# A change to a kernel

A Trainium2 kernel in raw Bass. Each change is traced through the code before it is run; then its result is given, and at the end why.

## The inputs

From the reference program:

~~~python
kernel_name = 'mk_decoder_postln_d2_seqx_r4_91c077'
~~~

The reference program's inputs, by name, type and shape:

~~~text
x: float32 [8, 256, 512]
ctx_2048: float32 [8, 256, 512]
mask_BxSxS2_ff0: float32 [8, 256, 256]
L0_attn_Wq: float32 [512, 2048]
L0_attn_Wk: float32 [512, 1024]
L0_attn_Wv: float32 [512, 1024]
L0_attn_Wg: float32 [512, 8]
L0_attn_Wc: float32 [2048, 512]
L0_attn_bc: float32 [512]
L0_ffn_w_router: float32 [512, 128]
L0_ffn_w_gate: float32 [512, 2048]
L0_ffn_w_up: float32 [512, 2048]
L0_ffn_w_down: float32 [256, 512]
L0_ffn_amplitudes: float32 [128, 8, 2]
L0_ffn_expert_scale: float32 [128]
L0_ffn_shared_w_gate: float32 [512, 512]
L0_ffn_shared_w_up: float32 [512, 512]
L0_ffn_shared_w_down: float32 [512, 512]
L1_attn_Wq: float32 [512, 512]
L1_attn_Wk: float32 [128, 512]
L1_attn_Wv: float32 [128, 512]
L1_attn_memory: float32 [128, 128]
L1_attn_memory_norm: float32 [128, 1]
L1_attn_memory_weight: float32 [1]
L1_xattn_wq: float32 [512, 512]
L1_xattn_bq: float32 [512]
L1_xattn_wk: float32 [512, 512]
L1_xattn_bk: float32 [512]
L1_xattn_wv: float32 [512, 512]
L1_xattn_bv: float32 [512]
L1_xattn_wo: float32 [512, 512]
L1_xattn_bo: float32 [512]
L1_ffn_router_w: float32 [8, 512]
L1_ffn_down_w: float32 [8, 16, 512]
L1_ffn_up_w: float32 [8, 512, 16]
~~~

## The kernel

This version passes the check below. Parts that the changes do not touch are left out, as marked.

~~~python
from contextlib import ExitStack
import numpy as np
import concourse.bass as bass
from concourse import mybir
F32 = mybir.dt.float32
F32R = mybir.dt.float32r
BF16 = mybir.dt.bfloat16
I32 = mybir.dt.int32
ALU = mybir.AluOpType
ACTF = mybir.ActivationFunctionType
AX = mybir.AxisListType
NT = 16
NP = 4
KC = 4
MAGIC = 12582912.0
NEG = -1.0e30
class Queue:
    def __init__(self, sem):
        self.sem, self.n, self.ops, self.seen, self.last = sem, 0, [], {}, None
    def wait(self, *tokens):
        for t in tokens:
            if t is None:
                continue
            sem, value = t
            if self.seen.get(sem.name, 0) < value:
                self.seen[sem.name] = value
                self.ops.append(["wait", (sem, value), {}, None])
    def put(self, name, *a, **k):
        self.ops.append([name, a, k, None])
        self.last = self.ops[-1]
    def mark(self):
        if self.last is None:
            return None
        if self.last[3] is None:
            self.n += 1
            self.last[3] = (self.sem, 1, self.n)
        return (self.sem, self.last[3][2])
    def step(self):
        t = self.mark()
        self.wait(t)
        return t
    def replay(self, calls, eng):
        for name, a, k, inc in self.ops:
# ... lines 44 to 47 left out
            if inc is not None:
                i.then_inc(inc[0], inc[1])
class Banks:
    def __init__(self, pe):
# ... lines 52 to 58 stand in the diff
        return b
    def give(self, b, n, *tokens):
        self.clock += 1
        for i in range(b, b + n):
            self.busy[i], self.free[i], self.age[i] = False, tokens, self.clock
def decoder(nc, d, out):
    ctx = ExitStack()
    with ctx:
        sems = [0]
        def sem(name):
            return ctx.enter_context(nc.semaphore(name))
        PE, ACT, DVE, POOL, SP = (Queue(sem(n)) for n in ("s_pe", "s_act", "s_dve", "s_pool", "s_sp"))
        QS = (PE, ACT, DVE, POOL)
        PS = ctx.enter_context(nc.psum_tensor("PS", [128, 8, 512], F32))
        banks = Banks(PE)
        def load(dst, src, after=()):
            SP.wait(*after)
            sems[0] += 1
            s = sem(f"s_d{sems[0]}")
            SP.put("dma", dst, src)
            SP.last[3] = (s, 16, 16)
            return (s, 16)
        def tensor(stack, name, shape, dt=F32):
            return stack.enter_context(nc.sbuf_tensor(name, shape, dt))
        def fence():
            marks = [q.mark() for q in QS]
            for q in (*QS, SP):
                q.wait(*[m for m in marks if m is not None and not (q is not SP and m[0].name == q.sem.name)])
            return marks
        xN = tensor(ctx, "xN", [128, NT, 512])
        soB = tensor(ctx, "soB", [128, 512])
        sw = tensor(ctx, "sw", [128, 4])
        so = tensor(ctx, "so", [128, 4])
        idF = tensor(ctx, "idF", [128, 128])
        onesF = tensor(ctx, "onesF", [128, 128])
        idB = tensor(ctx, "idB", [128, 128], BF16)
        onesel = tensor(ctx, "onesel", [128, 4, 32])
        st = tensor(ctx, "st", [128, 4, 6])
# ... lines 97 to 101 left out
        tx = [None] * NT
# ... lines 103 to 113 left out
        def split(dh, dl, src, *after, lo=None):
# ... lines 115 to 118 left out
            q.wait(th, *after)
            q.put("tensor_tensor", dl, src, dh.bitcast(F32), ALU.subtract)
            return th, q.mark()
        def mm3(o, s, m, first, last, pick_s, pick_m):
            sh, sl = s
            mh, ml = m
            for i, (a, b) in enumerate(((sh, mh), (sh, ml), (sl, mh))):
                PE.put("matmul", o, pick_s(a), pick_m(b), start=first and i == 0, stop=last and i == 2)
        def norm_parts(tiles):
            n = len(tiles)
            def stats():
                for i, t in enumerate(tiles):
                    DVE.wait(tx[t])
# ... lines 132 to 161 left out
        def norm(tiles, *after):
            DVE.wait(*after)
            a, b, c, e = norm_parts(tiles)
            a()
            b()
            c()
            e(DVE)
        def norm_fins(pairs_of):
            parts, last = {}, [None]
            def first(j):
                tiles = pairs_of(j)
                if tiles:
                    parts[j] = norm_parts(tiles)
                    DVE.wait(last[0])
                    parts[j][0]()
            def then(i):
                def f(j):
                    if j in parts:
                        parts[j][i]()
# ... lines 181 to 185 left out
        def add_to_x(t, src, *after):
            DVE.wait(tx[t], *after)
            DVE.put("tensor_tensor", xN[:, t, :], src, xN[:, t, :], ALU.add)
            tx[t] = DVE.mark()
            return tx[t]
        def turn(tiles, kc):
            b = banks.take()
            PE.wait(t_const)
            for i, t in enumerate(tiles):
                PE.wait(tx[t])
                PE.put("transpose", PS[:, b, i * 128:(i + 1) * 128], xN[:, t, kc * 128:(kc + 1) * 128], idF[:, :])
            return b, PE.mark()
        def turn_split(p, tX, XH, XL):
            toks = []
            for kc in range(KC):
                b, t = turn(range(4 * p, 4 * p + 4), kc)
                c = slice(512 * p, 512 * p + 512)
                th, tl = split(XH[:, kc, c], XL[:, kc, c], PS[:, b, :], t)
# ... lines 204 to 210 stand in the diff
            for j in range(J):
                base = 8 * j
                for i, f in enumerate(prep(j)):
                    at(base - 15 + min(i, 6), 5 + i, f)
                for u, o in enumerate((0, 1, 2, 2, 3, 4, 5, 5)):
                    at(base - 8 + o, 0, s1, j, u)
                at(base - 2, 0, rows, j)
# ... lines 218 to 224 stand in the diff
                for _, _, f, a in sorted(acts[slot], key=lambda x: (x[0], x[1])):
                    f(*a)
        keyed, row_room = {}, []
        def sends(key, pairs, *after):
            SP.wait(*after)
            if key not in keyed:
                keyed[key] = [sem("s_k%d" % len(keyed)), 0]
# ... lines 232 to 237 left out
        def add_pool(t, cols, src, *after):
            POOL.wait(tx[t], *after)
            POOL.put("tensor_tensor", xN[:, t, cols], src, xN[:, t, cols], ALU.add)
            tx[t] = POOL.mark()
            return tx[t]
        def turn_batch(j, XH, XL, *after):
            toks = []
            for c in (0, 2):
                b = banks.take()
                PE.wait(t_const, tx[2 * j], tx[2 * j + 1])
# ... lines 248 to 253 left out
                th, tl = split(XH[:, c:c + 2, :], XL[:, c:c + 2, :], PS[:, b, :].rearrange("p (a n) -> p a n", a=2),
# ... lines 255 to 258 left out
        def stack_q(key, z, QH, QL, *after):
            return sends(key, [(z[32 * r:32 * r + 32, :, :].rearrange("r (m i) t -> r i m t", i=4)[:, i, :, :].bitcast(F32),
                                s[32 * i:32 * i + 32, :, :].bitcast(F32))
                               for r, s in enumerate((QH, QH, QL)) for i in range(4)], *after)
        def maxima(key, M, mh, ml, z, t, *after):
# ... lines 264 to 270 left out
            th = ACT.mark()
            DVE.wait(th, *after)
            DVE.put("scalar_tensor_tensor", out=ml[:, :], in0=PS[0:16, b, 0:256], scalar=-1.0, in1=mh[:, :].bitcast(F32),
                    op0=ALU.mult, op1=ALU.subtract)
            tl = DVE.mark()
            banks.give(b, 1, tl)
            r = nc.dram_tensor("rows%d" % len(row_room), (2, 16, 256), F32, kind="Internal").ap()
# ... lines 278 to 280 left out
        def finish32(bd, nT, dT, rc, oN, *after):
# ... lines 282 to 293 left out
            tp = PE.mark()
            DVE.wait(tp, *after)
# ... lines 296 to 298 left out
            banks.give(b1, 1, t)
            for q in (0, 1):
                DVE.put("tensor_tensor", oN[:, q, :, :], PS[:, b + q, :].rearrange("p (h c) -> p h c", h=16),
# ... lines 302 to 383 stand in the diff
            gQK, gV, gC = W("gQK", [128, KC, 384]), W("gV", [128, KC, 256]), W("gC", [128, 2, 512])
            QKH, QKL = W("QKH", [128, KC, 384], F32R), W("QKL", [128, KC, 384], F32R)
            VH, VL = W("VH", [128, KC, 256], F32R), W("VL", [128, KC, 256], F32R)
            CH, CL = W("CH", [128, 2, 512], F32R), W("CL", [128, 2, 512], F32R)
            V = W("V", [128, NT, 2, 130])
            qk = W("qk", [128, 3, 512])
            A = W("A", [128, 2, 3, 128])
            E = W("E", [128, 2, 384])
# ... lines 392 to 400 left out
            xst = [V[:, 0:8, :, :].rearrange("p a b c -> p (a b c)")[:, 0:2048].rearrange("p (k n) -> p k n", k=4),
                   V[:, 8:16, :, :].rearrange("p a b c -> p (a b c)")[:, 0:2048].rearrange("p (k n) -> p k n", k=4)]
            tX = [None] * NP
# ... lines 404 to 433 left out
            for t in range(NT):
                PE.wait(*tX[t // 4])
# ... lines 436 to 453 left out
            DVE.wait(*tX[2], *tX[3])
# ... lines 455 to 688 left out
                def loads():
                    T["V", j] = sends(("cV", z), [(V[z][:, :, :], d["c"][:, 2 * j:2 * j + 2, :])], T.get(("pv", j - 3)))
                    for c in (0, 1):
                        T["kr", c] = sends(("ckr", c), [(kr[c][32 * r:32 * r + 32, :, :],
                                                        d["cS"][:, 8 * c:8 * c + 8, 256 * j:256 * j + 256])
                                                       for r in range(3)], *tkr[c])
# ... lines 695 to 725 left out
            def rows(j):
                T["m", j], T["r", j] = maxima(("cr", 0), M[j % 2], mh, ml, qs[j % 3], T["s", j], T.get(("r", j - 1)),
                                              T.get(("st", j - 3)))
# ... lines 729 to 768 left out
            def fin(j):
                T["f", j] = finish32(T["den"], nT, dT, rc, oN, T["n", j], T.get(("f", j - 1)), T.get(("x", j - 1)))
                for q in (0, 1):
                    T["x", j] = add_pool(2 * j + q, slice(0, 512), oN[:, q, :, :].rearrange("p h c -> p (h c)"), DVE.mark())
# ... lines 773 to 989 left out
        with ExitStack() as ph:
# ... lines 991 to 1012 left out
            zk = nc.dram_tensor("zk", (8, 2, 128, 256), F32, kind="Internal").ap()
# ... lines 1014 to 1123 left out
            def s1(j, u):
# ... lines 1125 to 1131 left out
                DVE.wait(PE.mark(), T.get(("m", j - 2)))
# ... lines 1133 to 1136 left out
            def rows(j):
                T["m", j], T["r", j] = maxima(("ar", 0), M[j % 2], mh, ml,
                                              qs[j % 3][:, :, :, :].rearrange("p h a t -> p (h a) t"), T["s", j],
                                              T.get(("r", j - 1)), T.get(("st", j - 3)))
            def stt(j, u):
# ... lines 1142 to 1150 left out
                ACT.wait(t, T.get(("pt", n - 6)), tw[1])
# ... lines 1152 to 1154 left out
            def pv(j, g):
                b = banks.take()
                n = 8 * j + 4 * g
                PE.wait(T["e", n + 3], T["V", j // 2])
# ... lines 1159 to 1166 left out
                ACT.wait(t, T.get(("f", j - 1)))
# ... lines 1168 to 1170 left out
            def fin(j):
# ... lines 1172 to 1181 left out
                DVE.wait(T["f", j], T.get(("x", j - 1)))
# ... lines 1183 to 1190 left out
                for q in (0, 1):
                    T["x", j] = add_pool(2 * bt + q, slice(256 * mp, 256 * mp + 256),
                                         oN[:, q, :, :, :].rearrange("p a h c -> p (a h c)"), t)
# ... lines 1194 to 1256 stand in the diff
                for c in range(KC):
# ... lines 1258 to 1412 stand in the diff
            wst, ust = W("fst", [128, KC, 136]), W("ust", [128, 512])
            WH, WL = W("fWH", [128, KC, 136], F32R), W("fWL", [128, KC, 136], F32R)
            UH, UL = W("UH", [128, 512], F32R), W("UL", [128, 512], F32R)
# ... lines 1416 to 1422 left out
            tX = [None] * NP
# ... lines 1424 to 1436 left out
            for p in range(NP):
# ... lines 1438 to 1440 left out
                PE.wait(*tw, *tX[p])
# ... lines 1442 to 1488 left out
                ACT.wait(tm)
# ... lines 1490 to 1495 left out
                for i in range(4):
                    b = banks.take()
                    PE.wait(th, tl, *tu_)
# ... lines 1499 to 1504 left out
                SP.wait(DVE.mark())
# ... lines 1506 to 1513 left out
            SP.wait(*[gates[("o", p)] for p in range(NP)])
        block = ctx.enter_context(nc.Block())
        @block.tensor
        def _(e):
            PE.replay({"matmul": e.matmul, "transpose": e.transpose}, e)
        @block.scalar
        def _(e):
            ACT.replay({"activation": e.activation}, e)
        @block.vector
        def _(e):
# ... lines 1524 to 1529 left out
        def _(e):
# ... lines 1531 to 1533 left out
        def _(e):
            SP.replay({"dma": e.dma_start}, e)
def kernel(**inputs):
# ... lines 1537 to 1541 left out
    tiles = lambda m: m.reshape(-1, 128, m.shape[-1]).transpose(1, 0, 2)
    x, c = a["x"].reshape(2048, 512), a["ctx_2048"].reshape(2048, 512)
    wq, wk, wv, wc = (a["L0_attn_" + n] for n in ("Wq", "Wk", "Wv", "Wc"))
    lay = {
# ... lines 1546 to 1551 stand in the diff
        "Wc": _np.stack([tiles(wc[256 * g:256 * g + 256, :]) for g in range(8)]),
        "Wg": tiles(a["L0_attn_Wg"]), "bc": a["L0_attn_bc"],
        "wr": tiles(a["L0_ffn_w_router"]),
        "gu": _np.stack([tiles(_np.concatenate([a["L0_ffn_w_gate"][:, 256 * k:256 * k + 256],
# ... lines 1556 to 1561 left out
        "xwk": tiles(a["L1_xattn_wk"].T), "xwv": tiles(a["L1_xattn_wv"].T),
        "xwq": tiles(a["L1_xattn_wq"]), "xwo": tiles(a["L1_xattn_wo"]),
# ... lines 1564 to 1578 left out
~~~

## The check

Each version is built for the chip and then run in the instruction-level simulator with its race detector on. The run must end, and the outputs must be finite and agree with the reference within bounds. A version can fail by a data race, a semaphore race, a deadlock, NaN or inf, wrong values, a read of memory that it has not written, or a refusal by the build. The simulator fills memory that was never written with NaN and refuses most reads of bytes that still belong to an earlier tile.

## Change 1, to the kernel above

~~~diff
--- before.py
+++ after.py
@@ -52,7 +52,7 @@
         self.pe, self.busy, self.free, self.age, self.clock = pe, [False] * 8, [()] * 8, list(range(-8, 0)), 0
     def take(self, n=1):
         starts = [b for b in range(0, 8, n) if not any(self.busy[b:b + n])]
-        b = min(starts, key=lambda s: max(self.age[s:s + n]))
+        b = min(starts, key=lambda s: (n == 1 and not self.busy[s ^ 1], max(self.age[s:s + n])))
         for i in range(b, b + n):
             self.busy[i] = True
             self.pe.wait(*self.free[i])
@@ -204,7 +204,7 @@
                 banks.give(b, 1, tl)
                 toks += [th, tl]
             tX[p] = toks
-        def drive(J, prep, s1, rows, st, pv, pv_at, fins):
+        def drive(J, prep, s1, rows, st, pv, pv_at, fins, pv_lag=2):
             acts = {}
             def at(slot, order, f, *a):
                 acts.setdefault(slot, []).append((order, len(acts), f, a))
@@ -218,7 +218,7 @@
                 for u in range(8):
                     at(base + u, 1, st, j, u)
                 for g, u in enumerate(pv_at):
-                    at(base + u + 2, 2, pv, j, g)
+                    at(base + u + pv_lag, 2, pv, j, g)
                 for lag, f in fins:
                     at(base + 7 + lag, 4, f, j)
             for slot in sorted(acts):
@@ -302,82 +302,6 @@
                         rc[:, q, :, :].broadcast_to([128, 16, 32]), ALU.mult)
             banks.give(b, 2, DVE.mark())
             return tp
-        def attention(units, mode, sc, Pb, Tb, nmb, mxb, evac):
-            causal = mode == "causal"
-            W = 384 if causal else 512
-            if causal:
-                rows = [(h + 2 * q, h, 0 if q == 0 else 128, 128 if q == 0 else 256) for q in (0, 1) for h in (0, 1)]
-            else:
-                rows = [(2 * a + c, a, 256 * c, 256) for a in (0, 1) for c in (0, 1)]
-            free_p, free_t = [None] * len(Pb), [None] * len(Tb)
-            hist = []
-            group = [None]
-            def scores(u, i):
-                b = banks.take(2)
-                PE.wait(*u["after"])
-                u["scores"](b)
-                t = PE.mark()
-                mx, nm, pb = mxb[i % len(mxb)], nmb[i % len(nmb)], Pb[i % len(Pb)]
-                src = PS[:, b:b + 2, :]
-                DVE.wait(t, free_p[i % len(Pb)])
-                if u.get("mask") is not None:
-                    u["mask"](b, mx)
-                elif causal:
-                    DVE.put("tensor_reduce", mx[:, 0:2], src[:, :, 0:128], AX.X, ALU.max)
-                    DVE.put("tensor_reduce", mx[:, 2:4], src[:, :, 128:384], AX.X, ALU.max)
-                else:
-                    DVE.put("tensor_reduce", mx[:, 0:4], src.rearrange("p a (c k) -> p (a c) k", c=2), AX.X, ALU.max)
-                DVE.step()
-                DVE.put("tensor_scalar", nm[:, :], mx[:, :], -sc, None, ALU.mult)
-                tn = DVE.mark()
-                ACT.wait(tn, free_p[i % len(Pb)])
-                for r, a, c0, w in rows:
-                    ACT.put("activation", pb[:, a, c0:c0 + w], src[:, a, c0:c0 + w], ACTF.Exp,
-                            bias=nm[:, r:r + 1], scale=sc)
-                te = ACT.mark()
-                banks.give(b, 2, te)
-                return te
-            def turns(i, te):
-                pb, tb = Pb[i % len(Pb)], Tb[i % len(Tb)]
-                b = banks.take(2)
-                PE.wait(te)
-                for a in (0, 1):
-                    for c in range(W // 128):
-                        PE.put("transpose", PS[:, b + a, 128 * c:128 * c + 128], pb[:, a, 128 * c:128 * c + 128], idF[:, :])
-                tt = PE.mark()
-                free_p[i % len(Pb)] = tt
-                q = evac(i)
-                q.wait(tt, free_t[i % len(Tb)])
-                if q is ACT:
-                    q.put("activation", tb[:, :, 0:W], PS[:, b:b + 2, 0:W], ACTF.Copy)
-                else:
-                    q.put("tensor_copy", tb[:, :, 0:W], PS[:, b:b + 2, 0:W])
-                tc = q.mark()
-                banks.give(b, 2, tc)
-                return tc
-            def values(u, i, tc):
-                tb = Tb[i % len(Tb)]
-                if u["first"]:
-                    group[0] = banks.take()
-                b = group[0]
-                PE.wait(tc)
-                for a, q, o, blocks in u["values"]:
-                    for n, (c, v) in enumerate(blocks):
-                        PE.put("matmul", PS[:, b, o:o + v.shape[1]], tb[:, a, c:c + 128], v,
-                               start=n == 0, stop=n == len(blocks) - 1)
-                tp = PE.mark()
-                free_t[i % len(Tb)] = tp
-                if u["last"] is not None:
-                    banks.give(b, 1, u["last"](b, tp))
-            n = len(units)
-            te, tc = [None] * n, [None] * n
-            for i in range(n + 2):
-                if i < n:
-                    te[i] = scores(units[i], i)
-                if 1 <= i <= n:
-                    tc[i - 1] = turns(i - 1, te[i - 1])
-                if i >= 2:
-                    values(units[i - 2], i - 2, tc[i - 2])
         with ExitStack() as ph:
             W = lambda name, shape, dt=F32: tensor(ph, name, shape, dt)
             XH, XL = W("aXH", [128, KC, 2048], F32R), W("aXL", [128, KC, 2048], F32R)
@@ -1194,63 +1118,36 @@
             n1, n2, n3, n4 = norm_fins(lambda j: (j - 1, j) if j % 2 else None)
             drive(16, prep, s1, rows, stt, pv, (3, 7), ((3, fin), (5, n1), (6, n2), (7, n3), (7, n4)))
             fence()
-        with ExitStack() as ph:
-            W = lambda name, shape, dt=F32: tensor(ph, name, shape, dt)
-            XH, XL = W("dXH", [128, KC, 2048], F32R), W("dXL", [128, KC, 2048], F32R)
-            wst = [W(f"xst{i}", [128, KC, 512]) for i in range(2)]
-            WKH, WKL = W("WKH", [128, KC, 512], F32R), W("WKL", [128, KC, 512], F32R)
-            WVH, WVL = W("WVH", [128, KC, 512], F32R), W("WVL", [128, KC, 512], F32R)
-            qw, ow = W("qw", [128, KC, 512], BF16), W("ow", [128, KC, 512], BF16)
-            qtmp, qb = W("qtmp", [128, 512]), W("qb", [128, 512], BF16)
-            boB, bvB = W("boB", [128, 512]), W("bvB", [128, 512])
-            bq, bk, bqs = W("bq", [128, 4]), W("bk", [128, 4]), W("bqs", [128, 4])
-            sxa = W("sxa", [128, 4])
-            sr = W("sr", [128, 1])
-            dg = W("dg", [128, 128])
-            sxB = W("sxB", [128, 512])
-            kT, qT = W("xkT", [128, 4, 512]), W("xqT", [128, 4, 512])
-            qxT = W("qxT", [128, KC, 512], BF16)
-            Vc = W("xV", [128, 4, 16, 33])
-            mk = [wst[i][:, 2, :].rearrange("p (a k) -> p a k", a=2) for i in range(2)]
-            Pb = [W(f"xPb{i}", [128, 2, 512]) for i in range(2)]
-            Tb = [wst[i][:, 0:2, :] for i in range(2)]
-            mxb = [W(f"xmx{i}", [128, 4]) for i in range(3)]
-            nmb = [W(f"xnm{i}", [128, 4]) for i in range(3)]
-            oN = W("xoN", [128, 2, 512])
-            rc = W("xrc", [128, 8, 1])
-            tl = {}
-            tl["wk"] = load(wst[0][:, :, :], d["xwk"])
-            tl["wv"] = load(wst[1][:, :, :], d["xwv"])
-            tv4 = [load(t_[:, :], d[n_]) for t_, n_ in ((bq, "bq"), (bk, "bk"))]
-            tv4 += [load(t_[:, :], d[n_].rearrange("(a n) -> a n", a=1).broadcast_to([128, 512]))
-                    for t_, n_ in ((bvB, "bv"), (boB, "bo"))]
-            twk = split(WKH[:, :, :], WKL[:, :, :], wst[0][:, :, :], tl["wk"], lo=POOL)
-            twv = split(WVH[:, :, :], WVL[:, :, :], wst[1][:, :, :], tl["wv"], lo=POOL)
-            tl["wq"] = load(wst[0][:, :, :], d["xwq"], after=twk)
-            tl["wo"] = load(wst[1][:, :, :], d["xwo"], after=twv)
-            POOL.put("memset", Vc[:, :, :, 32:33], 1.0)
-            t_on = POOL.mark()
-            DVE.wait(*tv4)
+        with ExitStack() as both:
+            qw = tensor(both, "qw", [128, KC, 512], BF16)
+            ow = tensor(both, "ow", [128, KC, 512], BF16)
+            boB = tensor(both, "boB", [128, 512])
+            bqs = tensor(both, "bqs", [128, 4])
+            qtmp, qb = tensor(both, "qtmp", [128, 512]), tensor(both, "qb", [128, 512], BF16)
+            sr, dg = tensor(both, "sr", [128, 1]), tensor(both, "dg", [128, 128])
+            zkH = nc.dram_tensor("zkH", (32, 16, 2048), F32, kind="Internal").ap()
+            zkL = nc.dram_tensor("zkL", (32, 16, 2048), F32, kind="Internal").ap()
+            zv = nc.dram_tensor("zv", (128, 16, 512), F32, kind="Internal").ap()
             INV = float(np.float32(1.0 / np.sqrt(32)))
-            DVE.put("tensor_scalar", bqs[:, :], bq[:, :], INV, None, ALU.mult)
-            t_bqs = DVE.mark()
-            tqb = [None]
+            tqb, tqt = [None], [None]
+            T = {}
             def quantise(src, s_out, *after):
                 DVE.wait(*after)
                 DVE.put("tensor_reduce", s_out, src, AX.X, ALU.max, apply_absolute_value=True)
                 DVE.step()
                 DVE.put("tensor_scalar", s_out, s_out, float(np.float32(1.0) / np.float32(127.0)), 1e-8, ALU.mult, ALU.max)
                 DVE.step()
+                DVE.wait(tqt[0])
                 DVE.put("reciprocal", sr[:, :], s_out)
-                DVE.step()
-                DVE.put("tensor_scalar", qtmp[:, :], src, sr[:, 0:1], 127.0, ALU.mult, ALU.min)
-                DVE.step()
-                DVE.put("tensor_scalar", qtmp[:, :], qtmp[:, :], -127.0, MAGIC, ALU.max, ALU.add)
-                DVE.step()
-                DVE.wait(tqb[0])
-                DVE.put("tensor_scalar", qb[:, :], qtmp[:, :], -MAGIC, None, ALU.add)
-                return DVE.mark()
-            def spread(dst_of, t, q=None):
+                POOL.wait(DVE.mark(), *after)
+                POOL.put("tensor_scalar", qtmp[:, :], src, sr[:, 0:1], 127.0, ALU.mult, ALU.min)
+                tqt[0] = POOL.step()
+                POOL.put("tensor_scalar", qtmp[:, :], qtmp[:, :], -127.0, MAGIC, ALU.max, ALU.add)
+                POOL.step()
+                POOL.wait(tqb[0])
+                POOL.put("tensor_scalar", qb[:, :], qtmp[:, :], -MAGIC, None, ALU.add)
+                return POOL.step()
+            def spread(dst_of, t, *after):
                 b = banks.take()
                 PE.wait(t, t_const)
                 ps = PS[:, b, 0:256].bitcast(BF16)
@@ -1258,155 +1155,294 @@
                     PE.put("transpose", ps[:, 128 * c:128 * c + 128], qb[:, 128 * c:128 * c + 128], idB[:, :])
                 tm = PE.mark()
                 tqb[0] = tm
-                ACT.wait(tm)
+                ACT.wait(tm, *after)
                 ACT.put("activation", dst_of, ps.rearrange("p (c n) -> p c n", c=4), ACTF.Copy)
                 t = ACT.mark()
                 banks.give(b, 1, t)
                 return t
-            t_qw = []
-            for w_, src, s_, key in ((qw, wst[0], sw, "wq"), (ow, wst[1], so, "wo")):
+            with ExitStack() as ph:
+                W = lambda name, shape, dt=F32: tensor(ph, name, shape, dt)
+                wst = [W(f"xst{i}", [128, KC, 512]) for i in range(2)]
+                wq = [W(f"xwq{i}", [128, KC, 512]) for i in range(2)]
+                WKH, WKL = W("WKH", [128, KC, 512], F32R), W("WKL", [128, KC, 512], F32R)
+                WVH, WVL = W("WVH", [128, KC, 512], F32R), W("WVL", [128, KC, 512], F32R)
+                XH = [W(f"xXH{i}", [128, KC, 512], F32R) for i in range(2)]
+                XL = [W(f"xXL{i}", [128, KC, 512], F32R) for i in range(2)]
+                KH, KL = W("xKH", [128, 4, 512], F32R), W("xKL", [128, 4, 512], F32R)
+                vs = W("xvs", [128, 2, 512])
+                bvB = W("bvB", [128, 512])
+                bq, bk = W("bq", [128, 4]), W("bk", [128, 4])
+                tk_ = load(wst[0][:, :, :], d["xwk"])
+                tv_ = load(wst[1][:, :, :], d["xwv"])
+                tb = [load(t_[:, :], d[n_]) for t_, n_ in ((bq, "bq"), (bk, "bk"))]
+                tb += [load(t_[:, :], d[n_].rearrange("(a n) -> a n", a=1).broadcast_to([128, 512]))
+                       for t_, n_ in ((bvB, "bv"), (boB, "bo"))]
+                twk = split(WKH[:, :, :], WKL[:, :, :], wst[0][:, :, :], tk_)
+                twv = split(WVH[:, :, :], WVL[:, :, :], wst[1][:, :, :], tv_, lo=POOL)
+                free = [twk, twv]
+                def context(p):
+                    z = p % 2
+                    t = load(wst[z][:, :, :], d["cT"][:, :, 512 * p:512 * p + 512], after=free[z])
+                    ACT.wait(T.get(("xu", p - 2)))
+                    DVE.wait(T.get(("xu", p - 2)))
+                    T["X", p] = free[z] = split(XH[z][:, :, :], XL[z][:, :, :], wst[z][:, :, :], t)
+                context(0)
+                tq_ = [load(wq[0][:, :, :], d["xwq"]), load(wq[1][:, :, :], d["xwo"])]
+                context(1)
+                DVE.wait(*tb)
+                DVE.put("tensor_scalar", bqs[:, :], bq[:, :], INV, None, ALU.mult)
+                t_bqs = DVE.mark()
+                t_qw = []
+                def weight(i):
+                    w_, s_ = ((qw, sw), (ow, so))[i // 4]
+                    o = i % 4
+                    t_qw.append((quantise(wq[i // 4][:, o, :], s_[:, o:o + 1], tq_[i // 4]),
+                                 w_[:, :, 128 * o:128 * o + 128]))
+                n = 0
+                for p in range(NP):
+                    z = p % 2
+                    for m in range(4):
+                        b = banks.take()
+                        PE.wait(*twk, *T["X", p])
+                        for kc in range(KC):
+                            mm3(PS[:, b, :], (WKH, WKL), (XH[z], XL[z]), kc == 0, kc == KC - 1,
+                                lambda a: a[:, kc, 128 * m:128 * m + 128], lambda a: a[:, kc, :])
+                        ACT.wait(PE.mark(), tb[1], T.get(("z", p - 1)))
+                        ACT.put("activation", KH[:, m, :], PS[:, b, :], ACTF.Identity, bias=bk[:, m:m + 1])
+                        th = ACT.mark()
+                        DVE.wait(th, T.get(("z", p - 1)))
+                        DVE.put("scalar_tensor_tensor", out=KL[:, m, :], in0=PS[:, b, :], scalar=bk[:, m:m + 1],
+                                in1=KH[:, m, :].bitcast(F32), op0=ALU.add, op1=ALU.subtract)
+                        tl = DVE.mark()
+                        banks.give(b, 1, tl)
+                    T["z", p] = sends(("zk", p), [(zz.rearrange("r (m i) t -> i r m t", i=4)[i, :, :, 512 * p:512 * p + 512],
+                                                   s[32 * i:32 * i + 32, :, :].bitcast(F32))
+                                                  for zz, s in ((zkH, KH), (zkL, KL)) for i in range(4)], th, tl)
+                    for i in range(4):
+                        b = banks.take()
+                        PE.wait(*twv)
+                        for kc in range(KC):
+                            mm3(PS[:, b, :], (XH[z], XL[z]), (WVH, WVL), kc == 0, kc == KC - 1,
+                                lambda a: a[:, kc, 128 * i:128 * i + 128], lambda a: a[:, kc, :])
+                        DVE.wait(PE.mark(), tb[2], T.get(("v", 4 * p + i - 2)))
+                        DVE.put("tensor_tensor", vs[:, i % 2, :], PS[:, b, :], bvB[:, :], ALU.add)
+                        t = DVE.mark()
+                        banks.give(b, 1, t)
+                        T["v", 4 * p + i] = sends(("zv", i % 2), [(zv[:, 4 * p + i, :], vs[:, i % 2, :])], t)
+                        if i % 2 and n < 8:
+                            if t_qw:
+                                t_qw[-1] = spread(t_qw[-1][1], t_qw[-1][0])
+                            weight(n)
+                            n += 1
+                    T["xu", p] = PE.mark()
+                    if p + 2 < NP:
+                        context(p + 2)
+                t_qw[-1] = spread(t_qw[-1][1], t_qw[-1][0])
+                b = banks.take()
                 for o in range(4):
-                    t = quantise(src[:, o, :], s_[:, o:o + 1], tl[key])
-                    t_qw.append(spread(w_[:, :, 128 * o:128 * o + 128], t))
-            b = banks.take()
-            for o in range(4):
-                DVE.wait(PE.mark())
-                DVE.put("tensor_scalar", dg[:, :], idF[:, :], so[:, o:o + 1], None, ALU.mult)
-                PE.wait(DVE.mark())
-                PE.put("matmul", PS[:, b, 128 * o:128 * o + 128], onesF[:, :], dg[:, :], start=True, stop=True,
-                       skip_group_check=True)
-            DVE.wait(PE.mark())
-            DVE.put("tensor_copy", soB[:, :], PS[:, b, :])
-            banks.give(b, 1, DVE.step())
-            tX = [None] * NP
-            tcs = [twk, twv]
-            for p in range(NP):
-                r = wst[p % 2]
-                t = load(r[:, :, :], d["cT"][:, :, 512 * p:512 * p + 512], after=tcs[p % 2] if p >= 2 else t_qw)
-                if p < 2:
-                    pass
-                tX[p] = list(split(XH[:, :, 512 * p:512 * p + 512], XL[:, :, 512 * p:512 * p + 512], r[:, :, :], t))
-                tcs[p % 2] = tX[p]
-            tu, tmk = None, [None, None]
-            t_all = [t for q in tX for t in q]
-            for q in (ACT, DVE, SP):
-                q.wait(*t_all)
-            for p in range(NP):
-                c = slice(512 * p, 512 * p + 512)
-                tk = []
-                for m in range(4):
-                    b = banks.take()
-                    PE.wait(*twk, *tX[p])
-                    for kc in range(KC):
-                        mm3(PS[:, b, :], (WKH, WKL), (XH, XL), kc == 0, kc == KC - 1,
-                            lambda a: a[:, kc, 128 * m:128 * m + 128], lambda a: a[:, kc, c])
-                    ACT.wait(PE.mark(), tu, *tv4)
-                    ACT.put("activation", kT[:, m, :], PS[:, b, :], ACTF.Identity, bias=bk[:, m:m + 1])
-                    tk.append(ACT.mark())
-                    banks.give(b, 1, tk[-1])
-                for i in range(4):
-                    b = banks.take()
-                    PE.wait(*twv)
-                    for kc in range(KC):
-                        mm3(PS[:, b, :], (XH, XL), (WVH, WVL), kc == 0, kc == KC - 1,
-                            lambda a: a[:, kc, 512 * p + 128 * i:512 * p + 128 * i + 128], lambda a: a[:, kc, :])
-                    DVE.wait(PE.mark(), tu, t_on)
-                    DVE.put("tensor_tensor", Vc[:, i, :, 0:32], PS[:, b, :].rearrange("p (h c) -> p h c", h=16),
-                            bvB[:, :].rearrange("p (h c) -> p h c", h=16), ALU.add)
-                    tk.append(DVE.mark())
-                    banks.give(b, 1, tk[-1])
-                tqx = []
-                bs = banks.take()
-                for i in range(4):
-                    t = quantise(xN[:, 4 * p + i, :], sxa[:, i:i + 1], tx[4 * p + i])
-                    ACT.wait(tu)
-                    tqx.append(spread(qxT[:, :, 128 * i:128 * i + 128], t))
                     DVE.wait(PE.mark())
-                    DVE.put("tensor_scalar", dg[:, :], idF[:, :], sxa[:, i:i + 1], None, ALU.mult)
+                    DVE.put("tensor_scalar", dg[:, :], idF[:, :], so[:, o:o + 1], None, ALU.mult)
                     PE.wait(DVE.mark())
-                    PE.put("matmul", PS[:, bs, 128 * i:128 * i + 128], onesF[:, :], dg[:, :], start=True, stop=True,
+                    PE.put("matmul", PS[:, b, 128 * o:128 * o + 128], onesF[:, :], dg[:, :], start=True, stop=True,
                            skip_group_check=True)
                 DVE.wait(PE.mark())
-                DVE.put("tensor_copy", sxB[:, :], PS[:, bs, :])
-                banks.give(bs, 1, DVE.step())
-                for m in range(4):
-                    b = banks.take()
-                    PE.wait(*tqx, *t_qw)
-                    for kc in range(KC):
-                        PE.put("matmul", PS[:, b, :], qw[:, kc, 128 * m:128 * m + 128], qxT[:, kc, :],
-                               start=kc == 0, stop=kc == KC - 1)
-                    DVE.wait(PE.mark(), tu)
-                    DVE.put("scalar_tensor_tensor", out=qT[:, m, :], in0=PS[:, b, :], scalar=sw[:, m:m + 1],
-                            in1=sxB[:, :], op0=ALU.mult, op1=ALU.mult)
-                    t = DVE.mark()
-                    banks.give(b, 1, t)
-                    ACT.wait(t, t_bqs)
-                    ACT.put("activation", qT[:, m, :], qT[:, m, :], ACTF.Identity, bias=bqs[:, m:m + 1], scale=INV)
-                    tk.append(ACT.mark())
-                for j in (0, 1):
-                    t_m = load(mk[j][:, :, :], d["mask"][:, 4 * p + 2 * j:4 * p + 2 * j + 2, :], after=(tmk[j],))
-                    units = []
-                    for hp in range(8):
-                        def sc_(b, j=j, hp=hp):
+                DVE.put("tensor_copy", soB[:, :], PS[:, b, :])
+                banks.give(b, 1, DVE.step())
+                tdg = PE.mark()
+                SP.wait(*[T["z", p] for p in range(NP)], *[T["v", i] for i in (14, 15)])
+                for q in QS:
+                    q.wait(T["z", NP - 1], T["v", 14], T["v", 15])
+                fence()
+            with ExitStack() as ph:
+                W = lambda name, shape, dt=F32: tensor(ph, name, shape, dt)
+                QH, QL = W("xQH", [128, KC, 256], F32R), W("xQL", [128, KC, 256], F32R)
+                qs = [W(f"xqs{i}", [98, 16, 256], F32R) for i in range(3)]
+                ks = [W(f"xks{i}", [98, 16, 256], F32R) for i in range(3)]
+                V = [W(f"xV{i}", [128, 2, 512]) for i in range(2)]
+                PT = [W(f"xPT{i}", [128, 2, 512]) for i in range(3)]
+                nT, dT = W("xnT", [128, 4, 256]), W("xdT", [128, 256])
+                M = [W(f"xM{i}", [128, 2, 16]) for i in range(2)]
+                mh, ml = W("xmh", [16, 256], F32R), W("xml", [16, 256], F32R)
+                oN = W("xoN", [128, 2, 16, 32])
+                rc = W("xrc", [128, 2, 16, 1])
+                mk = [W(f"xmk{i}", [128, 2, 256]) for i in range(2)]
+                mr = W("xmr", [128, 2, 256])
+                mH = [W(f"xmH{i}", [128, 2, 256], F32R) for i in range(2)]
+                mL = [W(f"xmL{i}", [128, 2, 256], F32R) for i in range(2)]
+                idR = W("xid", [128, 128], F32R)
+                qxT, oT = W("xqx", [128, KC, 256], BF16), W("xoT", [128, KC, 128], BF16)
+                sxB, sx, sy = W("sxB", [128, 256]), W("sx", [128, 2]), W("sy", [128, 2])
+                for z in range(3):
+                    DVE.put("memset", ks[z][96:98, :, :].bitcast(F32), 1.0)
+                t_on = DVE.mark()
+                ACT.put("activation", idR[:, :], idF[:, :], ACTF.Copy)
+                t_id = ACT.mark()
+                def prep(j):
+                    z, y, c = j % 3, j % 2, slice(256 * j, 256 * j + 256)
+                    def loads():
+                        p = j // 2
+                        T["k", j] = sends(("xk", z), [(ks[z][32 * r:32 * r + 32, :, :].bitcast(F32), s[:, :, c])
+                                                      for r, s in enumerate((zkH, zkL, zkH))], T.get(("st", j - 3)), t_on)
+                        if j == 0:
+                            T["mr", 0] = sends(("xmr", 0), [(mr[:, :, :], d["maskT"][:, 0:2, :])])
+                        T["mk", j] = sends(("xmk", y), [(mk[y][:, :, :], d["mask"][:, 2 * j:2 * j + 2, :])],
+                                           T.get(("s", j - 2)))
+                    def q_in(i):
+                        t = quantise(xN[:, 2 * j + i, :], sx[:, i:i + 1], tx[2 * j + i], T.get(("dq", j - 1)))
+                        T["sx"] = spread(qxT[:, :, 128 * i:128 * i + 128], t, T.get(("qp", j - 1)))
+                        DVE.wait(T.get("dg"))
+                        DVE.put("tensor_scalar", dg[:, :], idF[:, :], sx[:, i:i + 1], None, ALU.mult)
+                        if i == 0:
+                            T["bs"] = banks.take()
+                        b = T["bs"]
+                        PE.wait(DVE.mark())
+                        PE.put("matmul", PS[:, b, 128 * i:128 * i + 128], onesF[:, :], dg[:, :], start=True, stop=True,
+                               skip_group_check=True)
+                        T["dg"] = PE.mark()
+                        if i == 1:
+                            DVE.wait(T["dg"], T.get(("dq", j - 1)))
+                            DVE.put("tensor_copy", sxB[:, :], PS[:, b, 0:256])
+                            banks.give(b, 1, DVE.step())
+                    def project():
+                        b = banks.take(2)
+                        PE.wait(T["sx"])
+                        for m in range(4):
+                            for kc in range(KC):
+                                PE.put("matmul", PS[:, b + m // 2, 256 * (m % 2):256 * (m % 2) + 256],
+                                       qw[:, kc, 128 * m:128 * m + 128], qxT[:, kc, :],
+                                       start=kc == 0, stop=kc == KC - 1, skip_group_check=True)
+                        t = PE.mark()
+                        T["qp", j] = t
+                        v = QL[:, :, :].bitcast(F32)
+                        DVE.wait(t, T.get(("q", j - 1)))
+                        for m in range(4):
+                            DVE.put("scalar_tensor_tensor", out=v[:, m, :],
+                                    in0=PS[:, b + m // 2, 256 * (m % 2):256 * (m % 2) + 256], scalar=sw[:, m:m + 1],
+                                    in1=sxB[:, :], op0=ALU.mult, op1=ALU.mult)
+                        t = DVE.mark()
+                        T["dq", j] = t
+                        banks.give(b, 2, t)
+                        ACT.wait(t, t_bqs, T.get(("q", j - 1)))
+                        for m in range(4):
+                            ACT.put("activation", v[:, m, :], v[:, m, :], ACTF.Identity, bias=bqs[:, m:m + 1], scale=INV)
+                        ACT.step()
+                        ACT.put("activation", QH[:, :, :], v, ACTF.Copy)
+                        th = ACT.mark()
+                        POOL.wait(th)
+                        POOL.put("tensor_tensor", QL[:, :, :], v, QH[:, :, :].bitcast(F32), ALU.subtract)
+                        T["q", j] = stack_q(("xq", z), qs[z], QH, QL, th, POOL.mark(), T.get(("st", j - 3)))
+                    def masks():
+                        T["V", j] = sends(("xV", y), [(V[y][:, :, :], zv[:, 2 * j:2 * j + 2, :])], T.get(("pv", j - 2)))
+                        ACT.wait(T.get(("st", j - 2)))
+                        POOL.wait(T.get(("st", j - 2)), T["mr", j])
+                        T["mT", j] = split(mH[y][:, :, :], mL[y][:, :, :], mr[:, :, :], T["mr", j], lo=POOL)
+                        if j < 7:
+                            T["mr", j + 1] = sends(("xmr", 0), [(mr[:, :, :], d["maskT"][:, 2 * j + 2:2 * j + 4, :])],
+                                                   *T["mT", j])
+                    return [loads, lambda: q_in(0), lambda: q_in(1), project], masks
+                def s1(j, u):
+                    z = j % 3
+                    b = banks.take(2)
+                    PE.wait(T["q", j], T["k", j])
+                    for a in (0, 1):
+                        for q in (0, 1):
+                            PE.put("matmul", PS[:, b + a, 256 * q:256 * q + 256],
+                                   qs[z][0:96, 2 * u + a, 128 * q:128 * q + 128], ks[z][0:96, 2 * u + a, :],
+                                   start=True, stop=True, skip_group_check=True)
+                    DVE.wait(PE.mark(), T.get(("m", j - 2)), T["mk", j])
+                    for a in (0, 1):
+                        for q in (0, 1):
+                            s = PS[:, b + a, 256 * q:256 * q + 256]
+                            DVE.put("tensor_tensor_reduce", out=s, in0=s, in1=mk[j % 2][:, q, :], scale=1.0,
+                                    scalar=-3.0e38, op0=ALU.add, op1=ALU.max,
+                                    accum_out=M[j % 2][:, q, 2 * u + a:2 * u + a + 1])
+                    T["s", j] = DVE.mark()
+                    banks.give(b, 2, T["s", j])
+                def rows(j):
+                    T["m", j], T["r", j] = maxima(("xr", 0), M[j % 2], mh, ml, qs[j % 3], T["s", j],
+                                                  T.get(("r", j - 1)), T.get(("st", j - 3)))
+                    masks_of[j]()
+                def stt(j, u):
+                    z = j % 3
+                    b = banks.take(2)
+                    PE.wait(T["r", j], *T["mT", j], t_id)
+                    for a in (0, 1):
+                        h = 2 * u + a
+                        for kt in (0, 1):
+                            PE.put("matmul", PS[:, b + a, 256 * kt:256 * kt + 256],
+                                   ks[z][0:98, h, 128 * kt:128 * kt + 128], qs[z][0:98, h, :],
+                                   start=kt == 0, stop=True, skip_group_check=True)
+                        for s in (mH, mL):
+                            PE.put("matmul", PS[:, b + a, :], idR[:, :],
+                                   s[j % 2][:, :, :].rearrange("p a k -> p (a k)"), start=False, stop=True,
+                                   skip_group_check=True)
+                    t = PE.mark()
+                    T["st", j] = t
+                    n = 8 * j + u
+                    ACT.wait(t, T.get(("pt", n - 3)))
+                    ACT.put("activation", PT[n % 3][:, :, :], PS[:, b:b + 2, :], ACTF.Exp)
+                    T["e", n] = ACT.mark()
+                    banks.give(b, 2, T["e", n])
+                def pv(j, u):
+                    g = u // 2
+                    if u == 0:
+                        T["den"] = banks.take()
+                    if u % 2 == 0:
+                        T["num"] = banks.take()
+                    bd, b = T["den"], T["num"]
+                    n = 8 * j + u
+                    PE.wait(T["e", n], T["V", j])
+                    for kt in (0, 1):
+                        for o in (b, bd):
                             for a in (0, 1):
-                                h = 2 * hp + a
-                                rows = slice(32 * (h % 4), 32 * (h % 4) + 32)
-                                for q in (0, 1):
-                                    PE.put("matmul", PS[:, b + a, 256 * q:256 * q + 256],
-                                           qT[rows, h // 4, 256 * j + 128 * q:256 * j + 128 * q + 128],
-                                           kT[rows, h // 4, 256 * j:256 * j + 256], start=True, stop=True,
-                                           skip_group_check=True)
-                        def mask(b, mx, j=j, t_m=t_m):
-                            DVE.wait(t_m)
-                            v = PS[:, b:b + 2, :]
-                            for a in (0, 1):
-                                for q in (0, 1):
-                                    s = v[:, a, 256 * q:256 * q + 256]
-                                    DVE.put("tensor_tensor_reduce", out=s, in0=s, in1=mk[j][:, q, :], scale=1.0,
-                                            scalar=-3.0e38, op0=ALU.add, op1=ALU.max,
-                                            accum_out=mx[:, 2 * a + q:2 * a + q + 1])
-                        vals = []
-                        for a in (0, 1):
-                            for q in (0, 1):
-                                h = 2 * hp + a
-                                vals.append((a, q, (4 * q + h % 4) * 33,
-                                             [(256 * q + 128 * k, Vc[:, 2 * j + k, h, :]) for k in (0, 1)]))
-                        def last(b, tp, j=j, hp=hp):
-                            v = PS[:, b, 0:264].rearrange("p (s c) -> p s c", s=8)
-                            DVE.wait(tp, DVE.mark())
-                            DVE.put("reciprocal", rc[:, :, :], v[:, :, 32:33])
-                            DVE.step()
-                            h0 = 4 * (hp // 2)
-                            for q in (0, 1):
-                                DVE.put("tensor_tensor", oN[:, q, 32 * h0:32 * h0 + 128].rearrange("p (h c) -> p h c", h=4),
-                                        v[:, 4 * q:4 * q + 4, 0:32], rc[:, 4 * q:4 * q + 4, :].broadcast_to([128, 4, 32]),
-                                        ALU.mult)
-                            return DVE.mark()
-                        units.append(dict(after=tk, scores=sc_, values=vals, first=hp % 2 == 0, mask=mask,
-                                          last=last if hp % 2 else None))
-                    attention(units, "full", 1.0, Pb, Tb, nmb, mxb, lambda i: ACT if i % 3 else DVE)
-                    DVE.step()
-                    tmk[j] = DVE.mark()
-                    for q in (0, 1):
-                        ti = 4 * p + 2 * j + q
-                        t = quantise(oN[:, q, :], sxa[:, 2 * j + q:2 * j + q + 1])
-                        oT = qxT[:, :, 128 * (2 * j + q):128 * (2 * j + q) + 128]
-                        t = spread(oT, t)
+                                i = 2 * (u % 2) + a
+                                h = 4 * g + i
+                                PE.put("matmul", PS[32 * i:32 * i + 32, o, 0:256],
+                                       V[j % 2][:, kt, 32 * h:32 * h + 32] if o == b else onesel[:, g, :],
+                                       PT[n % 3][:, a, 256 * kt:256 * kt + 256],
+                                       start=kt == 0 and (o == b or g == 0), stop=True, skip_group_check=True)
+                    t = PE.mark()
+                    T["pt", n] = T["pv", j] = t
+                    if u % 2:
+                        ACT.wait(t, T.get(("f", j - 1)))
+                        ACT.put("activation", nT[:, g, :], PS[:, b, 0:256], ACTF.Copy)
+                        T["n", j] = ACT.mark()
+                        banks.give(b, 1, T["n", j])
+                def fin(j):
+                    T["f", j] = finish32(T["den"], nT, dT, rc, oN, T["n", j], T.get(("f", j - 1)), T.get("oq"))
+                    T["o", j] = DVE.mark()
+                def q_out(i):
+                    def f(j):
+                        T["oq"] = quantise(oN[:, i, :, :].rearrange("p h c -> p (h c)"), sy[:, i:i + 1], T["o", j],
+                                           T.get(("y", i)))
+                        T["oT"] = spread(oT[:, :, :], T["oq"], T.get("ou"))
+                    return f
+                def out_(i):
+                    def f(j):
                         b = banks.take()
-                        PE.wait(t)
+                        PE.wait(T["oT"])
                         for kc in range(KC):
                             PE.put("matmul", PS[:, b, :], oT[:, kc, :], ow[:, kc, :], start=kc == 0, stop=kc == KC - 1)
-                        DVE.wait(PE.mark())
-                        DVE.put("scalar_tensor_tensor", out=qtmp[:, :], in0=PS[:, b, :], scalar=sxa[:, 2 * j + q:2 * j + q + 1],
+                        T["ou"] = PE.mark()
+                        ys = oN[:, i, :, :].rearrange("p h c -> p (h c)")
+                        DVE.wait(T["ou"], T["oq"])
+                        DVE.put("scalar_tensor_tensor", out=ys, in0=PS[:, b, :], scalar=sy[:, i:i + 1],
                                 in1=soB[:, :], op0=ALU.mult, op1=ALU.mult)
-                        t = DVE.step()
+                        t = DVE.mark()
+                        T["y", i] = t
                         banks.give(b, 1, t)
-                        DVE.put("tensor_tensor", qtmp[:, :], qtmp[:, :], boB[:, :], ALU.add)
-                        DVE.step()
-                        add_to_x(ti, qtmp[:, :])
-                    norm([4 * p + 2 * j, 4 * p + 2 * j + 1])
-                tu = PE.mark()
-            fence()
+                        POOL.wait(t)
+                        POOL.put("tensor_tensor", ys, ys, boB[:, :], ALU.add)
+                        POOL.step()
+                        T["oq"] = add_pool(2 * j + i, slice(0, 512), ys)
+                    return f
+                preps = [prep(j) for j in range(8)]
+                masks_of = [m for _, m in preps]
+                n1, n2, n3, n4 = norm_fins(lambda j: range(2 * j - 2, 2 * j + 2) if j % 2 else None)
+                drive(8, lambda j: preps[j][0], s1, rows, stt, pv, range(8),
+                      ((1, fin), (2, q_out(0)), (4, out_(0)), (4, q_out(1)), (6, out_(1)), (7, n1), (8, n2), (9, n3), (9, n4)),
+                      1)
+                fence()
         with ExitStack() as ph:
             W = lambda name, shape, dt=F32: tensor(ph, name, shape, dt)
             XH, XL = W("fXH", [128, KC, 2048], F32R), W("fXL", [128, KC, 2048], F32R)
@@ -1546,6 +1582,7 @@
         "x": tiles(x), "xT": tiles(x.T), "c": tiles(c), "cT": tiles(c.T),
         "cS": c.T.reshape(16, 32, 2048).transpose(1, 0, 2),
         "mask": tiles(a["mask_BxSxS2_ff0"].reshape(2048, 256)),
+        "maskT": tiles(a["mask_BxSxS2_ff0"].transpose(0, 2, 1).reshape(2048, 256)),
         "Wqk": _np.stack([tiles(_np.concatenate([wq[:, 256 * g:256 * g + 256], wk[:, 128 * g:128 * g + 128]], 1))
                           for g in range(8)]),
         "Wv": _np.stack([tiles(wv[:, 256 * g:256 * g + 256]) for g in range(4)]),
~~~

### Trace

1. The hunks, in order.
- `take`: the key now ranks a single bank with a free partner last.
- `drive`: new `pv_lag=2`, used in `at(base + u + pv_lag, 2, pv, j, g)`.
- `attention` is removed.
- The cross-attention phase is rebuilt. The tensors in `both` hold `qw, ow, boB, bqs, qtmp, qb, sr, dg`, with DRAM `zkH, zkL, zv`. The first inner phase projects K and V and quantises weights. The second runs `drive` over 8 batches.
- `quantise` moves three `tensor_scalar` to POOL, and `spread` takes extra waits.
- Host: a new `maskT`.

2. `take`. For n=1, `s ^ 1` stays in 0..7; for n=2 the first key is False. Could a pair run out? In the second phase the banks held across slots are `T["den"]`, `T["num"]` and `T["bs"]`. Singles prefer a half-used pair, and even three spread singles leave one aligned pair. Each `s1`/`stt` pair is given back inside the call. Every bank carries its `free` tokens to PE.

3. `pv_lag`. The earlier `drive(16, ..., (3, 7), ...)` passes none, so 2 holds there. The new call passes 1: `pv(j,u)` runs at slot 8j+u+1, order 2, after `stt` of that slot.

4. `quantise`, two calls back to back. DVE reduces into `s_out`, steps, then `DVE.wait(tqt[0])` before writing `sr`; `tqt[0]` is the earlier POOL read of `sr`. POOL waits `DVE.mark(), *after`, and steps between its ops, so `qtmp` is ordered even across Q7 cores. `qb` is protected by `POOL.wait(tqb[0])`, the last PE transposes. All operands are SBUF, so the ban on GpSimd in PSUM is respected. Does POOL's replay table hold `tensor_scalar`? Those lines are left out; nothing printed decides.

5. First phase, input slots. `context(0)` loads `wst[0]` after `twk`, `context(1)` loads `wst[1]` after `twv`; `context(2)` loads after `free[0]`, both split tokens. `XH[z]` is rewritten only after `("xu", p-2)`: for p=2, `("xu",0)` is set after the last V matmul of p=0. ACT and DVE both wait. With `lo` unset the printed `dl` put goes on a hidden `q`; the explicit DVE wait matches DVE.

6. K. ACT writes `KH` with bias; DVE waits `th` and writes `KL`, and the bank is freed by `tl`, which follows `th`. So ACT and DVE never read one bank together. The next p waits `("z", p-1)` on both engines. The DMA views: `"r (m i) t -> i r m t"` at i gives [32,4,512], equal to `s[32*i:32*i+32]`. Head is 4m+i, the same order as `stack_q`.

7. V. `vs` has two halves. Tile 4p+i waits `("v", 4p+i-2)`, and semaphore `("zv", i%2)` is raised again only after DVE has seen the earlier DMA. The increments of one semaphore therefore stay ordered.

8. Weights. Odd i runs `weight(n)`: two per p, eight in all. A pending `qb` is always spread before the next `weight`, and the last after the loop. `soB` is built by four single matmuls in one bank. Each `start=True` clears bits, not data, and no column is accumulated afterwards.

9. Phase boundary. SP and all of QS wait for `("z",3)`, `("v",14)`, `("v",15)`, SP for all z; then `fence()`. Earlier z were met through ACT's and DVE's waits. The DRAM reads and the reuse of bytes are ordered.

10. Space, in bytes per partition. Second phase: QH/QL 8192, qs 49152, ks 49152, V 8192, PT 12288, nT 4096, dT 1024, M 256, mh/ml 2048, oN 4096, rc 128, mk 4096, mr 2048, mH/mL 8192, idR 512, qxT 2048, oT 1024, sxB 1024, sx/sy 16: 157584. `both`: 13844. Sum 171428. Globals have hidden lines, so the total is open. The removed phase: XH/XL 65536, wst 16384, WK/WV 32768, qw/ow 8192, qtmp/qb 3072, boB/bvB 4096, kT/qT 16384, qxT 4096, Vc 8448, Pb 8192, dg 512, sxB 2048, oN 4096, small about 200: about 174020. The new one is smaller beside the same globals.

11. Preparations. For j: loads at 8j-15, `q_in` at -14 and -13, `project` at -12.
- `ks[j%3]` waits `("st", j-3)`, issued by 8j-17, and `t_on`, so the ones in rows 96:98 precede any read.
- `mk[y]` waits `("s", j-2)`, issued by 8j-19.
- `qxT` waits `("qp", j-1)`; `sxB` waits `("dq", j-1)`, and `DVE.step()` orders its read; `dg` waits `T["dg"]`.
- `QL` holds the unrounded query through `v`. DVE and ACT wait `("q", j-1)`; `ACT.step()` orders the copy; POOL subtracts in place, and the DMA waits for POOL.

12. `project` PSUM: two groups share a bank, but group m=0 ends before m=1 clears bits, so no partial sum is lost.

13. Masks at 8j-2. `mH[j%2]` waits `("st", j-2)`, last issued at 8j-9; `V[y]` waits `("pv", j-2)`, last at 8j-8. `mr` for j+1 waits both `mT` tokens. `maskT` puts keys on partitions, tile 2j+kt, matching `PS[key, 256*kt + query]`.

14. `stt`. The kt=0 matmul clears the whole bank; kt=1 with `start=False` writes columns 256:512 whose bits are clear, hence overwrites. Then both mask matmuls add over 512 columns. By the PSUM rules in the Trainium skill this gives scores plus mask minus maximum. The identity product needs a finite mask (0 times inf is NaN). Are the values finite? The inputs do not show.

15. `pv`. `PT[n%3]` waits `("pt", n-3)`: `pv(n-2)` was put at slot n-1, so the token exists. Numerator: heads i take quadrant 32i with their own start. Denominator: quadrants 0,1 start at u=0, 2,3 at u=1, then accumulate for g=1..3; bits are per quadrant, so no clearing crosses. `V` and `PT` are both fp32.

16. Finishing. `pv(j,7)` and `fin(j)` share slot 8j+8, orders 2 and 4. `q_out(0)` 8j+9, `out_(0)` then `q_out(1)` at 8j+11, `out_(1)` 8j+13; `fin(j+1)` at 8j+16 waits `T["oq"]`, the last `add_pool`. `out_` overwrites `oN` after `T["oq"]`, POOL's last read. `oT` waits `ou`; `sy` waits `("y", i)`.

17. Norms for odd j cover tiles 2j-2..2j+1, starting at 8j+14, after `out_(1)`. Their q inputs were read many slots earlier, and `tx` carries the add's token.

18. Deadlock: every token is created before it is waited for in emission order, so no cycle forms. The net number of semaphores grows by about ten; the total is hidden.

19. No fault follows from the printed lines. The riskiest new access is the in-place reuse of `oN` as the output row, closed by `DVE.wait(T["ou"], T["oq"])` and by `T.get("oq")` in `fin`. What remains is unseen: POOL's replay table, the mask's values and the semaphore total. The forecast is a pass.

Verdict before the run: it passes the check (chance of passing: 77 in 100).

### Result

The version passed the check.

## Why change 1 passed

A near version failed with a data race:

~~~text
RaceCondition: Single-core race (core 0)
WRITE(xmr) without proper synchronization with prior op WRITE(xmr) that updates s_k26 to 16, but this WRITE only waited on s_k26 >= 0. Both are SDMA packets (numbered per (queue, engine) ring, over the whole run, in the order their producers registered them): prior is packets on HWDGE queue of SP (qSPDynamicHW) engines 0,1,2,3,4,5,6,7,8,9,10,11,12,13,14,15 (#457 on engine 0); current is packets on HWDGE queue of SP (qSPDynamicHW) engines 0,1,2,3,4,5,6,7,8,9,10,11,12,13,14,15 (#474 on engine 0): same ring (engine 0), but no packet from #457 up to (not including) #474 carries DMB or WB, and a bi [cut]
[cut]
~~~

From that version to this one:

~~~diff
--- before.py
+++ after.py
@@ -1284,6 +1284,6 @@
                         T["k", j] = sends(("xk", z), [(ks[z][32 * r:32 * r + 32, :, :].bitcast(F32), s[:, :, c])
                                                       for r, s in enumerate((zkH, zkL, zkH))], T.get(("st", j - 3)), t_on)
-                        T["mr", j] = sends(("xmr", 0), [(mr[:, :, :], d["maskT"][:, 2 * j:2 * j + 2, :])],
-                                           *T.get(("mT", j - 1), ()))
+                        if j == 0:
+                            T["mr", 0] = sends(("xmr", 0), [(mr[:, :, :], d["maskT"][:, 0:2, :])])
                         T["mk", j] = sends(("xmk", y), [(mk[y][:, :, :], d["mask"][:, 2 * j:2 * j + 2, :])],
                                            T.get(("s", j - 2)))
@@ -1337,4 +1337,7 @@
                         POOL.wait(T.get(("st", j - 2)), T["mr", j])
                         T["mT", j] = split(mH[y][:, :, :], mL[y][:, :, :], mr[:, :, :], T["mr", j], lo=POOL)
+                        if j < 7:
+                            T["mr", j + 1] = sends(("xmr", 0), [(mr[:, :, :], d["maskT"][:, 2 * j + 2:2 * j + 4, :])],
+                                                   *T["mT", j])
                     return [loads, lambda: q_in(0), lambda: q_in(1), project], masks
                 def s1(j, u):
~~~

The single buffer `mr` was the likeliest place to break, because all eight batches reload it. In this version `masks()` of batch j runs from `rows` at slot 8j-2. It first does `split(mH[y], mL[y], mr, ...)`, whose ACT and POOL instructions wait for `T["mr", j]`, and only then sends batch j+1 with `*T["mT", j]`. The reload therefore follows both readers, and through them the earlier load. `T["mr", j + 1]` exists at slot 8j-2, before `masks` of j+1 asks for it at 8j+6.

The near version reloaded `mr` in `loads` with `*T.get(("mT", j - 1), ())`. `loads` of j runs at slot 8j-15, but `masks` of j-1 stores that token only at 8j-10. The key is absent for every j, so the default `()` silently adds no wait. For j = 1 the slots are -7 and -2. The message shows this: the second `WRITE(xmr)` "only waited on s_k26 >= 0" after a write that "updates s_k26 to 16", the first load's completion. The pair is loads 0 and 1.

The message reports the same ring with no barrier between the packets. The Trainium skill's DMA page agrees that a shared queue does not order two DMAs; only the completion semaphore does.

On a chip. No chip run of this version is shown, and a pass in the simulator leaves that open.

The trace in hindsight. Step 13 decided it with "`mr` for j+1 waits both `mT` tokens", the very line the near version lacked, though it did not set the slot of the reload against that of the token. Step 18's claim that tokens exist before their waits covers this only in general. Step 19 ranked the `oN` reuse as riskier, while the near run points to `mr`. The space sums 157584, 13844 and 171428 recount correctly. The pass settles, for the check, the doubts over POOL's replay table, finite mask values, total space and the number of semaphores.

To carry over. When a software-pipelined emitter fetches a token with `T.get(key, ())`, compute the slot that stores the token and the slot that asks for it: a request emitted earlier becomes no wait at all. Check this first for single buffers reloaded by DMA.
